# Hand-over of the split features (high and low parts) at the start of phase 1: which semaphores carry block 0 and which carry blocks 1 to 7

A Trainium2 kernel in raw Bass, reviewed for correctness before it was run.

## The reference

~~~python
import numpy as np
import jax
import jax.numpy as jnp
def _softmax(x, axis=-1):
    return jax.nn.softmax(x, axis=axis)
def _gelu(x):
    return jax.nn.gelu(x, approximate=True)
def _silu(x):
    return jax.nn.silu(x)
def _sigmoid(x):
    return jax.nn.sigmoid(x)
def _layernorm(x, axis=-1, eps=1e-05):
    m = jnp.mean(x, axis=axis, keepdims=True)
    v = jnp.var(x, axis=axis, keepdims=True)
    return (x - m) / jnp.sqrt(v + eps)
def _scatter_add(tgt, idx, src, axis=0):
    return tgt.at[idx].add(src)
def _segment_sum(src, seg, n):
    return jax.ops.segment_sum(src, seg, n)
kernel_name = 'mk_adj_resnorm_d2_adj_r2_e39ee8'
def setup_inputs(seed: int=0):
    np.random.seed(seed)
    _w = jnp.asarray
    def _rec_inputs():
        import jax
        import jax.numpy as jnp
        _gk = jax.random.key(seed)
        x = -0.000929 + 1 * jax.random.normal(jax.random.fold_in(_gk, 1), (4096, 128), jnp.float32)
        _a = jax.random.bernoulli(jax.random.fold_in(_gk, 2), 0.00195312, (4096, 4096))
        _a = jnp.logical_or(_a, jnp.swapaxes(_a, -1, -2))
        _a = jnp.logical_or(_a, jnp.eye(4096, dtype=bool))
        _af = _a.astype(jnp.float32)
        _af = _af * jax.random.uniform(jax.random.fold_in(_gk, 3), (4096, 4096), jnp.float32, 0.05, 5.41998)
        adj = _af
        return (x, adj)
    x, adj = _rec_inputs()
    def _L0_gnn_setup():
        import jax, jax.numpy as jnp
        import numpy as np
        IN_F, OUT_F = (128, 128)
        R, LEV, N = (2, 2, 4096)
        JD = (R - 1) * LEV + 1
        key = jax.random.key(seed)
        ks = jax.random.split(key, 7)
        x = jax.random.normal(ks[0], (N, IN_F), dtype=jnp.float32)
        d_list = jax.random.uniform(ks[1], (JD, N), dtype=jnp.float32)
        U = jax.random.normal(ks[2], (N, N), dtype=jnp.float32)
        Vt = jax.random.normal(ks[3], (N, N), dtype=jnp.float32)
        bound = float(np.sqrt(6.0 / (IN_F + OUT_F)))
        weight = jax.random.uniform(ks[4], (IN_F, OUT_F), dtype=jnp.float32, minval=-bound, maxval=bound)
        filt = jax.random.uniform(ks[5], (JD, N), dtype=jnp.float32, minval=0.9, maxval=1.1)
        bias = jnp.zeros((OUT_F,), dtype=jnp.float32)
        return {'x': x, 'd_list': d_list, 'U': U, 'Vt': Vt, 'weight': weight, 'filt': filt, 'bias': bias}
    _L0_gnn_all = _L0_gnn_setup()
    _L0_gnn_in = {k: v for k, v in _L0_gnn_all.items() if k in ('d_list', 'weight', 'filt', 'bias')}
    del _L0_gnn_all
    def _L1_gnn_setup():
        import jax, jax.numpy as jnp
        import numpy as np
        N = 8192
        IN_DIM = 128
        OUT_DIM = 128
        def _message(X, A, W):
            deg = jnp.sum(A, axis=1, keepdims=True)
            A_norm = A / jnp.where(deg > 0, deg, 1.0)
            return A_norm @ X @ W
        key = jax.random.key(seed)
        k1, k2, k3, k4 = jax.random.split(key, 4)
        X = jax.random.normal(k1, (N, IN_DIM), dtype=jnp.float32)
        A = jax.random.uniform(k2, (N, N), dtype=jnp.float32)
        W_in = jax.random.normal(k3, (IN_DIM, OUT_DIM), dtype=jnp.float32) / np.sqrt(IN_DIM)
        W_out = jax.random.normal(k4, (IN_DIM, OUT_DIM), dtype=jnp.float32) / np.sqrt(IN_DIM)
        return {'X': X, 'A': A, 'W_in': W_in, 'W_out': W_out}
    _L1_gnn_all = _L1_gnn_setup()
    _L1_gnn_in = {k: v for k, v in _L1_gnn_all.items() if k in ('W_in', 'W_out')}
    del _L1_gnn_all
    return {'x': x, 'adj': adj, 'L0_gnn_d_list': _L0_gnn_in['d_list'], 'L0_gnn_weight': _L0_gnn_in['weight'], 'L0_gnn_filt': _L0_gnn_in['filt'], 'L0_gnn_bias': _L0_gnn_in['bias'], 'L1_gnn_W_in': _L1_gnn_in['W_in'], 'L1_gnn_W_out': _L1_gnn_in['W_out']}
def reference(x, adj, L0_gnn_d_list, L0_gnn_weight, L0_gnn_filt, L0_gnn_bias, L1_gnn_W_in, L1_gnn_W_out):
    import jax
    import jax.numpy as jnp
    def _L0_gnn_ref(x, d_list, U, Vt, weight, filt, bias):
        import jax, jax.numpy as jnp
        import numpy as np
        IN_F, OUT_F = (128, 128)
        R, LEV, N = (2, 2, 4096)
        JD = (R - 1) * LEV + 1
        xw = x @ weight
        Vxw = Vt @ xw
        scale = jnp.sum(d_list * filt * d_list, axis=0)
        out = U @ (scale[:, None] * Vxw)
        return out + bias
    def _L1_gnn_ref(X, A, W_in, W_out):
        import jax, jax.numpy as jnp
        import numpy as np
        N = 8192
        IN_DIM = 128
        OUT_DIM = 128
        def _message(X, A, W):
            deg = jnp.sum(A, axis=1, keepdims=True)
            A_norm = A / jnp.where(deg > 0, deg, 1.0)
            return A_norm @ X @ W
        X_in = _message(X, A, W_in)
        X_out = _message(X, A.T, W_out)
        return X_in + X_out
    x = _layernorm(x + _L0_gnn_ref(x, L0_gnn_d_list, adj, adj, L0_gnn_weight, L0_gnn_filt, L0_gnn_bias), axis=-1)
    x = _layernorm(x + _L1_gnn_ref(x, adj, L1_gnn_W_in, L1_gnn_W_out), axis=-1)
    return x
_drawn_inputs = setup_inputs
def setup_inputs(seed=0):
    import zlib
    import numpy as np
    out = dict(_drawn_inputs(seed))
    spreads = {'L0_gnn_bias': (0.0, 0.1)}
    factors = {}
    for name, (base, spread) in spreads.items():
        noise = np.random.default_rng([zlib.crc32(name.encode()), seed]).standard_normal(out[name].shape)
        drawn = base * np.exp(spread * noise) if base else spread * noise
        out[name] = jnp.asarray(drawn.astype(out[name].dtype))
    for name, factor in factors.items():
        out[name] = (out[name] * factor).astype(out[name].dtype)
    return out
~~~

## The kernel before

This version failed with a semaphore race:

~~~text
SemaphoreRace: Activation (I-544) increments semaphore 141:x_hi_ready from 1 to 2 and is not ordered after DVE (I-1652)'s wait for it >= 1, which can be met by DVE (I-1650) (incremented it to 1) and also by this update: on hardware the wait may pass after either.
~~~

~~~python
from contextlib import ExitStack
import concourse.bass as bass
from concourse import mybir
F32 = mybir.dt.float32
F32R = mybir.dt.float32r
BF16 = mybir.dt.bfloat16
ALU = mybir.AluOpType
ACT = mybir.ActivationFunctionType
AX_X = mybir.AxisListType.X
P = 128
TPB = 4
BLK = P * TPB
RING = 6
EPS = 1e-5
LINE = 4 * BLK
WARM = 9
LEAD = 4
def graph_kernel(nc, x_t, adj_b, adjT_b, coef_t, W0, bias, W_in, W_out, ident_d, out):
    NB = adj_b.shape[0]
    NT = NB * TPB
    KD = coef_t.shape[2]
    HB = NB // 2
    lead = [(J, I) for J in range(NB - 2) for I in range(LEAD)]
    lead += [(J, I) for I in range(LEAD) for J in (NB - 2, NB - 1)]
    phase1 = lead + [((I + 1 + k) % NB, I) for I in range(LEAD, NB) for k in range(NB)]
    phase2 = []
    for I in range(NB - 2, -1, -1):
        both, alone = list(range(NB - 1, I, -1)), list(range(I + 1)) if I < LEAD else []
        while both or alone:
            if alone:
                phase2.append((alone.pop(0), I))
            if len(both) > 1 or not alone:
                phase2.append((both.pop(0), I))
    z2_rows = [[("z2", I, J) for J in range(HB, NB)] for I in range(NB)]
    y_rows = [[("y", J, I) for J in range(I + 1)] for I in range(NB)]
    rest = [("z2", I, J) for I in range(NB - 1, -1, -1) for J in range(HB)] + sum(z2_rows[:HB], [])
    for I in range(HB):
        rest += y_rows[I] + z2_rows[HB + I]
    rest += sum(y_rows[HB:], [])
    N1 = len(phase1)
    N2 = N1 + len(phase2)
    N4 = N2 + len(rest)
    chunks = phase1 + phase2 + [c[1:] for c in rest]
    is_z2 = [False] * N2 + [c[0] == "z2" for c in rest]
    last1 = [max(n for n in range(N1) if chunks[n][1] == I) for I in range(NB)]
    x_from = [min(n for n in range(N1) if chunks[n][0] == J) for J in range(NB)]
    HELD = [N1 - 4, N1 - 3, N1 - 2]
    first2 = {I: min(N1 + k for k, c in enumerate(phase2) if c[1] == I) for I in range(NB - 1)}
    last2 = {I: N1 + k for k, (J, I) in enumerate(phase2) if J == I + 1}
    last4 = [n for n in range(N2, N4) if not is_z2[n] and chunks[n][0] == chunks[n][1]]
    last_z2 = [max(n for n in range(N2, N4) if is_z2[n] and chunks[n][1] == J) for J in range(NB)]
    last_sum = [max(n for n in range(N2, N4) if is_z2[n] and chunks[n][0] // HB == k) for k in range(2)]
    w_out_at = {last_z2[J] + (3 + J - HB if J >= HB else 2): J for J in range(NB)}
    w_in_at = {last4[I] + 3: I for I in range(NB - 1)}
    assert not set(w_out_at) & set(w_in_at)
    NAT_H, NAT_Y = {}, {}
    for k, n in enumerate(sorted(list(w_out_at) + list(w_in_at))):
        if n in w_out_at:
            NAT_H[w_out_at[n]] = 2 * NB + k
        else:
            NAT_Y[w_in_at[n]] = 2 * NB + k
    NAT_Y[NB - 1] = 4 * NB - 1
    both = [n for n in range(N1, N2) if chunks[n][0] > chunks[n][1]]
    y_behind = {both[3]: both[:1]}
    for n in both[4:]:
        done = sum(len(m) for m in y_behind.values())
        many = 2 if n == both[6] else 1
        y_behind[n] = both[done:done + many]
    y_rest = both[sum(len(m) for m in y_behind.values()):]
    y_at = {m: n for n in y_behind for m in y_behind[n]}
    save_at = {I: y_at.get(last2[I], N2 + 1) + (2 if I > NB - 4 else 3) for I in range(NB - 1)}
    turn1 = {28: 0}
    for I in range(1, NB - 1):
        turn1[LEAD * NB + I if I < LEAD else last1[I] + 2] = I
    v_from = {n + 2: turn1[n] for n in turn1}
    v_from[N1 + 1] = NB - 1
    diag1 = {last1[I] + 4: I for I in range(LEAD, NB - 1)}
    def held(n):
        return chunks[n][1] >= LEAD and (chunks[n][0] == chunks[n][1] or n in HELD)
    rank = {}
    def ranked(n):
        rank[n] = len(rank) + 1
    for n in range(N1):
        if not held(n):
            ranked(n)
        if n in diag1:
            ranked(last1[diag1[n]])
    for n in HELD + [N1 - 1]:
        ranked(n)
    for n in range(N1, N2):
        if n not in both:
            ranked(n)
        for m in y_behind.get(n, []):
            ranked(m)
    for n in y_rest + list(range(N2, N4)):
        ranked(n)
    TILEWISE, HALVES = range(2), range(2, 4 * LEAD)
    parts = [TPB if n in TILEWISE else 2 if n < LEAD * NB else 1 for n in range(N4)]
    order = sorted(rank, key=rank.get)
    slot_of, landed, landings = [], [], [0] * RING
    for n in range(N4):
        slot = n if n < RING else slot_of[order[n - RING]]
        landings[slot] += 0 if n in TILEWISE else 16
        slot_of.append(slot)
        landed.append(landings[slot])
    def with_sums(n):
        J, I = chunks[n]
        return J <= I and I >= LEAD if n < N1 else n < N2 or is_z2[n]
    hi_at, lo_at = [], []
    hi_count = lo_count = 0
    for n in range(N4):
        hi_at.append([hi_count + (t if n < LEAD * NB or with_sums(n) else 0) + 1 for t in range(TPB)])
        lo_at.append([lo_count + t * parts[n] // TPB + 1 for t in range(TPB)])
        hi_count, lo_count = hi_at[n][-1], lo_at[n][-1]
    NAT_O = NB
    def o_saved(I):
        return 2 * NB - 1 - LEAD - I
    with ExitStack() as ctx:
        def sb(name, shape, dt=F32):
            return ctx.enter_context(nc.sbuf_tensor(name, shape, dt))
        def pb(name, banks):
            return ctx.enter_context(nc.psum_tensor(name, [P, banks, BLK], F32))
        def sem(name):
            return ctx.enter_context(nc.semaphore(name))
        CHUNK = 4 * TPB * BLK
        ring_at = nc.sbuf_top // LINE * LINE - 2 * RING * CHUNK
        raw, lo, hi = [], [], []
        for r in range(RING):
            at = ring_at + 2 * r * CHUNK
            raw.append(nc.alloc_sbuf_tensor_at(f"raw{r}", [P, TPB, BLK], F32, offset=at))
            lo.append(nc.alloc_sbuf_tensor_at(f"lo{r}", [P, TPB, BLK], F32R, offset=at))
            hi.append(nc.alloc_sbuf_tensor_at(f"hi{r}", [P, TPB, BLK], F32R, offset=at + CHUNK))
        pair_at = -(-nc.sbuf_base // LINE) * LINE
        sb("unused", [P, (pair_at - nc.sbuf_base) // 32 * 8])
        x_hi = sb("x_hi", [P, NT, P], F32R)
        x_lo = sb("x_lo", [P, NT, P], F32R)
        v_hi = sb("v_hi", [P, NT, P], F32R)
        v_lo = sb("v_lo", [P, NT, P], F32R)
        rows = sb("rows", [P, NT, P])
        part = sb("part", [P, NB - 1, BLK])
        turned = sb("turned", [P, 2, BLK])
        w0 = sb("w0", [P, P])
        w_in = sb("w_in", [P, P])
        w_out = sb("w_out", [P, P])
        ident = sb("ident", [P, P])
        bias_b = sb("bias_b", [P, P])
        coef = sb("coef", [P, 2, KD, NT])
        ctmp = sb("ctmp", [P, KD, NT])
        scale = sb("scale", [P, NT])
        sums = sb("sums", [P, 2, NT, NB])
        deg = sb("deg", [P, 2, NT])
        dtmp = sb("dtmp", [P, 3, NT])
        eps = sb("eps", [P, 1])
        stats = sb("stats", [P, TPB, 6])
        mv = sb("mv", [P, 2, TPB, 2])
        std = sb("std", [P, 2, TPB])
        rstd = sb("rstd", [P, 2, TPB])
        newt = sb("newt", [P, TPB])
        shift = sb("shift", [P, 2, TPB])
        warm = sb("warm", [P, BLK], BF16)
        assert nc.sbuf_base <= ring_at
        accA = pb("accA", 2)
        accB = pb("accB", 2)
        nat = pb("nat", 2)
        accC = pb("accC", 2)
        z_acc = [accA[:, 0], accA[:, 1], accC[:, 0], accC[:, 1]][:LEAD]
        z_acc += [accA[:, I % 2] for I in range(LEAD, NB)]
        z2_acc = [accC[:, 0], accC[:, 1], accB[:, 1], accB[:, 0]]
        s_x = [sem(f"x_loaded{b}") for b in range(NB)]
        s_small = sem("small_loaded")
        s_tile = [[sem(f"tile{t}_of_chunk{n}_loaded") for t in range(TPB)] for n in TILEWISE]
        s_half = [sem(f"first_half_loaded{r}") for r in range(RING)]
        s_raw = [sem(f"raw_loaded{r}") for r in range(RING)]
        s_st = sem("out_stored")
        s_warm = sem("warm_ready")
        s_hi = sem("hi_ready")
        s_pool = sem("pool_step")
        s_xlo = sem("x_lo_ready")
        s_sc = sem("scale_ready")
        s_tz = sem("turned_by_act")
        s_vhi = sem("v_hi_ready")
        s_ys = sem("y_part_saved")
        s_std = sem("deviation_ready")
        s_lh = sem("last_half_turned")
        s_out = sem("out_ready")
        s_xhi = sem("x_hi_ready")
        s_xlo0 = sem("x_lo_of_block_0_ready")
        s_lo = sem("lo_ready")
        s_v = sem("v_ready")
        s_os = sem("o_taken")
        s_ty = sem("turned_y_ready")
        s_nat = sem("nat_read")
        s_x1 = sem("x1_ready")
        s_var = sem("variance_ready")
        s_rs = sem("scale_shift_ready")
        s_fin = sem("last_tiles_ready")
        s_dve = sem("dve_step")
        s_rel = sem("chunks_released")
        s_z1 = sem("z_done")
        s_o = sem("o_done")
        s_n = sem("nat_filled")
        last_bank = [accB[:, 0], accB[:, 1], accC[:, 0], accC[:, 1]]
        small = [(w0[:], W0), (coef[:], coef_t), (ident[:], ident_d),
                 (bias_b[:], bias.rearrange("(a f) -> a f", a=1).broadcast_to([P, P])),
                 (w_out[:], W_out), (w_in[:], W_in)]
        block = ctx.enter_context(nc.Block())
        def block_of(I):
            return slice(TPB * I, TPB * I + TPB)
        def store(queue, I, tiles):
            lo_t, hi_t = TPB * I + tiles[0], TPB * I + tiles[-1] + 1
            queue.dma_start(out[P * lo_t:P * hi_t, :].rearrange("(t p) f -> p t f", p=P),
                            rows[:, lo_t:hi_t, :]).then_inc(s_st, 16)
        BY_ACT = [(0, 0), (0, 2), (1, 0)]
        def load_tile(queue, n, t):
            J, I = chunks[n]
            queue.dma_start(raw[slot_of[n]][:, t], adjT_b[J, I, :, t]).then_inc(s_tile[n][t], 16)
        @block.sync
        def _(sp):
            def load(n):
                if n >= RING:
                    sp.wait_ge(s_rel, n - RING + 1)
                a, b = chunks[n]
                src = adj_b if is_z2[n] else adjT_b
                slot = slot_of[n]
                if n in HALVES:
                    sp.dma_start(raw[slot][:, 0:2], src[a, b, :, 0:2]).then_inc(s_half[slot], 16)
                    sp.dma_start(raw[slot][:, 2:4], src[a, b, :, 2:4]).then_inc(s_raw[slot], 16)
                else:
                    sp.dma_start(raw[slot][:], src[a, b]).then_inc(s_raw[slot], 16)
            def load_x(b):
                sp.dma_start(rows[:, block_of(b)], x_t[:, block_of(b)]).then_inc(s_x[b], 16)
            load_x(0)
            for n in range(N4):
                for b in range(1, NB):
                    if n == x_from[b] - 1:
                        load_x(b)
                if n in TILEWISE:
                    for t in range(TPB):
                        if (n, t) not in BY_ACT:
                            load_tile(sp, n, t)
                else:
                    load(n)
                if n >= last1[0] - 9 and n - (last1[0] - 9) < len(small):
                    dst, src = small[n - (last1[0] - 9)]
                    sp.dma_start(dst, src).then_inc(s_small, 16)
                if n - 16 in last4:
                    r = last4.index(n - 16)
                    sp.wait_ge(s_out, r + 1)
                    store(sp, r, range(TPB))
            for r in range(NB - 1):
                if last4[r] + 16 >= N4:
                    sp.wait_ge(s_out, r + 1)
                    store(sp, r, range(TPB))
            sp.wait_ge(s_fin, 1)
            store(sp, NB - 1, range(0, 2))
            sp.wait_ge(s_st, 16 * (NB + 1))
        @block.scalar
        def _(act):
            def split(n):
                slot = slot_of[n]
                K, C = chunks[n]
                if n not in TILEWISE and n not in HALVES:
                    act.wait_ge(s_raw[slot], landed[n])
                if with_sums(n):
                    to = sums[:, 1 if is_z2[n] else 0]
                    for t in range(TPB):
                        nc.scalar.activation(hi[slot][:, t], raw[slot][:, t], ACT.Copy,
                                             accum_out=to[:, TPB * K + t, C:C + 1]).then_inc(s_hi, 1)
                elif n < LEAD * NB:
                    for t in range(TPB):
                        if n in TILEWISE:
                            act.wait_ge(s_tile[n][t], 16)
                        elif n in HALVES and t == 0:
                            act.wait_ge(s_half[slot], landed[n])
                        elif n in HALVES and t == 2:
                            act.wait_ge(s_raw[slot], landed[n])
                        nc.scalar.activation(hi[slot][:, t], raw[slot][:, t], ACT.Copy).then_inc(s_hi, 1)
                else:
                    nc.scalar.activation(hi[slot][:], raw[slot][:], ACT.Copy).then_inc(s_hi, 1)
            def turn_z(I):
                if I < LEAD:
                    act.wait_ge(s_rel, rank[last1[I]])
                else:
                    act.wait_ge(s_z1, I - LEAD + 1)
                if I >= 2:
                    act.wait_ge(s_n, I - 1)
                nc.scalar.activation(turned[:, I % 2], z_acc[I], ACT.Copy).then_inc(s_tz, 1)
            def v_first(I):
                if I == 0:
                    act.wait_ge(s_sc, 1)
                act.wait_ge(s_n, I + 1)
                for t in range(TPB):
                    row = TPB * I + t
                    last = nc.scalar.activation(v_hi[:, row], nat[:, I % 2, P * t:P * t + P], ACT.Identity,
                                                scale=scale[:, row:row + 1])
                last.then_inc(s_vhi, 1)
            def turn_h(J):
                act.wait_ge(s_rel, rank[last_z2[J]])
                act.wait_ge(s_n, NAT_H[J] - 1)
                nc.scalar.activation(turned[:, NAT_H[J] % 2], z2_acc[J % HB], ACT.Copy).then_inc(s_tz, 1)
            def save_y(I):
                act.wait_ge(s_rel, rank[last2[I]])
                act.wait_ge(s_os, o_saved(I))
                nc.scalar.activation(part[:, I], accA[:, I % 2], ACT.Copy).then_inc(s_ys, 1)
            def deviation(k):
                act.wait_ge(s_var, k + 1)
                nc.scalar.activation(std[:, k % 2], mv[:, k % 2, :, 1], ACT.Sqrt,
                                     bias=eps[:, 0:1]).then_inc(s_std, 1)
            def put_out(k, r, tiles):
                act.wait_ge(s_rs, k - NB + 1)
                for t in tiles:
                    row = TPB * r + t
                    last = nc.scalar.activation(rows[:, row], rows[:, row], ACT.Identity,
                                                bias=shift[:, k % 2, t:t + 1], scale=rstd[:, k % 2, t:t + 1])
                last.then_inc(s_out, 1)
            def x_first(b):
                act.wait_ge(s_x[b], 16)
                nc.scalar.activation(x_hi[:, block_of(b)], rows[:, block_of(b)], ACT.Copy).then_inc(s_xhi, 1)
            for n, t in BY_ACT:
                load_tile(nc.scalar, n, t)
            for n in range(N4):
                for b in range(1, NB):
                    if n == x_from[b] - 1:
                        x_first(b)
                split(n)
                if n in turn1:
                    turn_z(turn1[n])
                if n == N1:
                    turn_z(NB - 1)
                if n in v_from:
                    v_first(v_from[n])
                for I in range(NB - 1, -1, -1):
                    if n == (N1 + 4 if I == NB - 1 else last2[I] + (5 if I == NB - 2 else 4)):
                        deviation(NB - 1 - I)
                for I in range(NB - 2, -1, -1):
                    if n == save_at[I]:
                        save_y(I)
                if n - 1 in w_out_at:
                    turn_h(w_out_at[n - 1])
                for r in range(NB - 1):
                    if n == last4[r] + 8:
                        deviation(NB + r)
                for r in range(NB - 1):
                    if n == min(last4[r] + 10, N4 - 1):
                        put_out(NB + r, r, range(TPB))
            act.wait_ge(s_rel, rank[N4 - 1])
            act.wait_ge(s_n, NAT_Y[NB - 1] - 1)
            for at in (slice(0, P), slice(P, 4 * P)):
                nc.scalar.activation(turned[:, 1, at], accA[:, 1, at], ACT.Copy).then_inc(s_lh, 1)
            deviation(2 * NB - 1)
            act.wait_ge(s_fin, 2)
            store(nc.scalar, NB - 1, range(2, 4))
        @block.gpsimd
        def _(pool):
            for b in range(1, NB):
                pool.wait_ge(s_xhi, b + 1)
                nc.gpsimd.tensor_tensor(x_lo[:, block_of(b)], rows[:, block_of(b)], x_hi[:, block_of(b)],
                                        ALU.subtract).then_inc(s_xlo, 1)
            pool.wait_ge(s_small, 16 * len(small))
            nc.gpsimd.tensor_tensor(ctmp[:], coef[:, 0], coef[:, 1], ALU.mult).then_inc(s_pool, 1)
            pool.wait_ge(s_pool, 1)
            nc.gpsimd.tensor_tensor(ctmp[:], ctmp[:], coef[:, 0], ALU.mult).then_inc(s_pool, 1)
            pool.wait_ge(s_pool, 2)
            for k in range(1, KD):
                to = s_sc if k == KD - 1 else s_pool
                first = ctmp[:, 0] if k == 1 else scale[:]
                nc.gpsimd.tensor_tensor(scale[:], first, ctmp[:, k], ALU.add).then_inc(to, 1)
                if k < KD - 1:
                    pool.wait_ge(s_pool, k + 2)
        @block.vector
        def _(dve):
            steps = [0]
            def then(ins):
                steps[0] += 1
                ins.then_inc(s_dve, 1)
                dve.wait_ge(s_dve, steps[0])
            def low(n):
                slot = slot_of[n]
                size = TPB // parts[n]
                for k in range(parts[n]):
                    at = slice(size * k, size * (k + 1))
                    dve.wait_ge(s_hi, hi_at[n][size * (k + 1) - 1])
                    nc.vector.tensor_tensor(lo[slot][:, at], raw[slot][:, at], hi[slot][:, at],
                                            ALU.subtract).then_inc(s_lo, 1)
            def x_start():
                dve.wait_ge(s_x[0], 16)
                nc.vector.tensor_copy(x_hi[:, block_of(0)], rows[:, block_of(0)]).then_inc(s_xhi, 1)
                dve.wait_ge(s_xhi, 1)
                nc.vector.tensor_tensor(x_lo[:, block_of(0)], rows[:, block_of(0)], x_hi[:, block_of(0)],
                                        ALU.subtract).then_inc(s_xlo0, 1)
            def inverse(k, at):
                a, b, c = dtmp[:, 0, at], dtmp[:, 1, at], dtmp[:, 2, at]
                then(nc.vector.tensor_reduce(a, sums[:, k, at], AX_X, ALU.add))
                then(nc.vector.tensor_scalar(b, a, 0.0, None, ALU.is_gt))
                then(nc.vector.tensor_tensor(c, a, b, ALU.mult))
                then(nc.vector.tensor_scalar(b, b, -1.0, 1.0, ALU.mult, ALU.add))
                then(nc.vector.tensor_tensor(a, b, c, ALU.add))
                then(nc.vector.reciprocal(deg[:, k, at], a))
            def biased(b):
                dve.wait_ge(s_xlo, NB - 1)
                for t in range(TPB * b, TPB * b + TPB):
                    last = nc.vector.tensor_tensor(rows[:, t], rows[:, t], bias_b[:], ALU.add)
                then(last)
            def v_block(I):
                dve.wait_ge(s_vhi, I + 1)
                for t in range(TPB):
                    row = TPB * I + t
                    last = nc.vector.scalar_tensor_tensor(v_lo[:, row], nat[:, I % 2, P * t:P * t + P],
                                                          scale[:, row:row + 1], v_hi[:, row], ALU.mult, ALU.subtract)
                last.then_inc(s_v, 1)
            def o_part(I):
                dve.wait_ge(s_rel, rank[last1[I]])
                nc.vector.tensor_copy(part[:, I], accB[:, I % 2]).then_inc(s_os, 1)
            def o_sum(I):
                u = 2 * NB - 1 - I
                dve.wait_ge(s_n, u - 1)
                if I == NB - 1:
                    dve.wait_ge(s_v, NB)
                    dve.wait_ge(s_rel, rank[N1 - 1])
                else:
                    dve.wait_ge(s_o, NB - 1 - I)
                if I < LEAD or I == NB - 1:
                    nc.vector.tensor_copy(turned[:, u % 2], accB[:, I % 2]).then_inc(s_os, 1)
                    return
                dve.wait_ge(s_os, o_saved(I) - 1)
                nc.vector.tensor_tensor(turned[:, u % 2], accB[:, I % 2], part[:, I], ALU.add).then_inc(s_os, 1)
            def moments(k, I, tiles):
                for t in tiles:
                    last = nc.vector.bn_stats(stats[:, t], rows[:, TPB * I + t])
                then(last)
                for t in tiles:
                    last = nc.vector.bn_aggr(mv[:, k % 2, t], stats[:, t])
                last.then_inc(s_var, 1)
            def inverse_std(k):
                dve.wait_ge(s_std, k + 1)
                r, var, q = rstd[:, k % 2], mv[:, k % 2, :, 1], newt[:]
                then(nc.vector.reciprocal(r, std[:, k % 2]))
                then(nc.vector.scalar_tensor_tensor(q, var, EPS, r, ALU.add, ALU.mult))
                then(nc.vector.scalar_tensor_tensor(q, q, -0.5, r, ALU.mult, ALU.mult))
                then(nc.vector.scalar_tensor_tensor(r, q, 1.5, r, ALU.add, ALU.mult))
            def x1_block(I):
                k = NB - 1 - I
                dve.wait_ge(s_n, NAT_O + k + 1)
                nc.vector.tensor_tensor(rows[:, block_of(I)], nat[:, k % 2].rearrange("p (t f) -> p t f", t=TPB),
                                        rows[:, block_of(I)], ALU.add).then_inc(s_nat, 1)
                dve.wait_ge(s_nat, k + 1)
                moments(k, I, range(TPB))
            def x1_parts(I):
                k = NB - 1 - I
                inverse_std(k)
                for t in range(TPB):
                    last = nc.vector.tensor_scalar(rows[:, TPB * I + t], rows[:, TPB * I + t], mv[:, k % 2, t, 0:1],
                                                   rstd[:, k % 2, t:t + 1], ALU.subtract, ALU.mult)
                then(last)
                then(nc.vector.tensor_copy(x_hi[:, block_of(I)], rows[:, block_of(I)]))
                nc.vector.tensor_tensor(x_lo[:, block_of(I)], rows[:, block_of(I)], x_hi[:, block_of(I)],
                                        ALU.subtract).then_inc(s_x1, 1)
            def h_block(J):
                dve.wait_ge(s_n, NAT_H[J] + 1)
                dve.wait_ge(s_x1, NB)
                for t in range(TPB * J, TPB * J + TPB):
                    last = nc.vector.scalar_tensor_tensor(rows[:, t], nat[:, NAT_H[J] % 2, P * (t % TPB):P * (t % TPB) + P],
                                                          deg[:, 0, t:t + 1], rows[:, t], ALU.mult, ALU.add)
                last.then_inc(s_nat, 1)
            def y_sum(r):
                dve.wait_ge(s_rel, rank[last4[r]])
                dve.wait_ge(s_n, NAT_Y[r] - 1)
                nc.vector.tensor_tensor(turned[:, NAT_Y[r] % 2], accA[:, r % 2], part[:, r], ALU.add).then_inc(s_ty, 1)
            def update(r, t, bank):
                row = TPB * r + t
                return nc.vector.scalar_tensor_tensor(rows[:, row], bank[:, P * t:P * t + P], deg[:, 1, row:row + 1],
                                                      rows[:, row], ALU.mult, ALU.add)
            def out_block(k, r):
                e = NAT_Y[r]
                if k >= NB + 2:
                    dve.wait_ge(s_out, k - NB - 1)
                dve.wait_ge(s_n, e + 1)
                for t in range(TPB):
                    last = update(r, t, nat[:, e % 2])
                last.then_inc(s_nat, 1)
                dve.wait_ge(s_nat, e + 1 - NB)
                moments(k, r, range(TPB))
            def out_scale(k):
                inverse_std(k)
                nc.vector.scalar_tensor_tensor(shift[:, k % 2], mv[:, k % 2, :, 0], -1.0, rstd[:, k % 2],
                                               ALU.mult, ALU.mult).then_inc(s_rs, 1)
            nc.vector.memset(warm[:], 0.0).then_inc(s_warm, 1)
            then(nc.vector.memset(eps[:], EPS))
            for n in range(N4):
                if n == 0:
                    x_start()
                low(n)
                if n in v_from and n < N1:
                    v_block(v_from[n])
                for I in range(NB - 1):
                    if n == last1[I] + 7 and I >= LEAD:
                        o_part(I)
                if n >= 40 and (n - 40) % 3 == 0 and (n - 40) // 3 < NB:
                    biased((n - 40) // 3)
                if n == N1:
                    v_block(NB - 1)
                if n == N1 + 2:
                    o_sum(NB - 1)
                if n == N1 + 3:
                    x1_block(NB - 1)
                    o_sum(NB - 2)
                    x1_parts(NB - 1)
                if n == N1 + 4:
                    x1_block(NB - 2)
                if n == N1 + 5:
                    x1_parts(NB - 2)
                for I in range(NB - 3, -1, -1):
                    if n == last2[I] + (3 if I == NB - 3 else 2):
                        o_sum(I)
                    if n == last2[I] + 4:
                        x1_block(I)
                        x1_parts(I)
                if n == N2:
                    inverse(0, slice(0, NT))
                if n - 3 in w_out_at:
                    h_block(w_out_at[n - 3])
                for k in range(2):
                    if n == last_sum[k] + 1:
                        inverse(1, slice(HB * TPB * k, HB * TPB * (k + 1)))
                for r in range(NB - 1):
                    if n == last4[r] + 8:
                        out_scale(NB + r)
                    if n == last4[r] + 6:
                        out_block(NB + r, r)
                    if n == last4[r] + 3:
                        y_sum(r)
            r = NB - 1
            k = NB + r
            dve.wait_ge(s_out, k - NB - 1)
            for t in range(TPB):
                dve.wait_ge(s_n, NAT_Y[r] + t + 1)
                last = update(r, t, last_bank[t])
            then(last)
            moments(k, r, range(TPB))
            inverse_std(k)
            for t in range(TPB):
                row = TPB * r + t
                last = nc.vector.tensor_scalar(rows[:, row], rows[:, row], mv[:, k % 2, t, 0:1],
                                               rstd[:, k % 2, t:t + 1], ALU.subtract, ALU.mult)
                if t % 2:
                    last.then_inc(s_fin, 1)
        @block.tensor
        def _(pe):
            def product(acc, r_hi, r_lo, K, n, first, last):
                h, l = hi[slot_of[n]], lo[slot_of[n]]
                def by_hi(t):
                    if t == 0 or hi_at[n][t] > hi_at[n][t - 1]:
                        pe.wait_ge(s_hi, hi_at[n][t])
                    nc.tensor.matmul(acc, r_hi[:, TPB * K + t], h[:, t], start=(first and t == 0), stop=False)
                    if n == 0 and t == 0:
                        pe.wait_ge(s_xlo0, 1)
                    elif n in x_from and t == 0:
                        pe.wait_ge(s_xlo, K)
                    nc.tensor.matmul(acc, r_lo[:, TPB * K + t], h[:, t], start=False, stop=False)
                def by_lo(t):
                    if t == 0 or lo_at[n][t] > lo_at[n][t - 1]:
                        pe.wait_ge(s_lo, lo_at[n][t])
                    return nc.tensor.matmul(acc, r_hi[:, TPB * K + t], l[:, t], start=False,
                                            stop=(last and t == TPB - 1))
                early = n in TILEWISE
                for t in range(TPB):
                    by_hi(t)
                    if early and t:
                        by_lo(t - 1)
                for t in range(TPB - 1 if early else 0, TPB):
                    mm = by_lo(t)
                return mm
            def room(e):
                if 2 <= e < NB + 2:
                    pe.wait_ge(s_v, e - 1)
                elif e >= NB + 2:
                    pe.wait_ge(s_nat, e - NB - 1)
            def by_rows(e, w):
                room(e)
                for t in range(TPB):
                    to = slice(P * t, P * t + P)
                    mm = nc.tensor.matmul(nat[:, e % 2, to], turned[:, e % 2, to], w[:], start=True, stop=True)
                mm.then_inc(s_n, 1)
            def transposes(e):
                room(e)
                for t in range(TPB):
                    to = slice(P * t, P * t + P)
                    mm = nc.tensor.transpose(nat[:, e % 2, to], turned[:, e % 2, to], ident[:])
                mm.then_inc(s_n, 1)
            def turn_z(I):
                pe.wait_ge(s_tz, I + 1)
                if I == 0:
                    pe.wait_ge(s_small, 16 * len(small))
                by_rows(I, w0)
            def turn_o(I):
                pe.wait_ge(s_os, o_saved(I))
                transposes(NAT_O + NB - 1 - I)
            def o_product(n, first, last):
                J, I = chunks[n]
                pe.wait_ge(s_v, J + 1)
                return product(accB[:, I % 2], v_hi, v_lo, J, n, first, last)
            def o_first(n):
                J, I = chunks[n]
                if J == 0 and I >= LEAD + 2:
                    pe.wait_ge(s_os, I - LEAD - 1)
                return o_product(n, J == 0, J == I)
            def y_product(n):
                J, I = chunks[n]
                pe.wait_ge(s_x1, NB - J)
                if J == NB - 1:
                    pe.wait_ge(s_tz, NB)
                    if I <= NB - 4:
                        pe.wait_ge(s_ys, NB - 3 - I)
                product(accA[:, I % 2], x_hi, x_lo, J, n, J == NB - 1, J == I + 1).then_inc(s_rel, 1)
            pe.wait_ge(s_warm, 1)
            for _ in range(WARM):
                nc.tensor.matmul(accB[:, 0], warm[:, 0:P], warm[:], start=True, stop=True)
            for n in range(N1):
                J, I = chunks[n]
                if n in x_from:
                    pe.wait_ge(s_xhi, J + 1)
                first = J == ((I + 1) % NB if I >= LEAD else 0)
                if first and I >= LEAD:
                    pe.wait_ge(s_tz, I - 1 if I - 2 >= LEAD else I % 2 + 1)
                mm = product(z_acc[I], x_hi, x_lo, J, n, first, n == last1[I])
                if I < LEAD or J > I:
                    mm.then_inc(s_rel, 1)
                elif J == I:
                    mm.then_inc(s_z1, 1)
                elif n not in HELD:
                    o_first(n).then_inc(s_rel, 1)
                if n in turn1:
                    turn_z(turn1[n])
                if n in diag1:
                    o_first(last1[diag1[n]]).then_inc(s_rel, 1)
            o_first(HELD[0]).then_inc(s_rel, 1)
            turn_z(NB - 1)
            o_first(HELD[1]).then_inc(s_rel, 1)
            o_first(HELD[2]).then_inc(s_rel, 1)
            o_first(N1 - 1).then_inc(s_rel, 1)
            for n in range(N1, N2):
                J, I = chunks[n]
                if n == first2[I]:
                    pe.wait_ge(s_os, o_saved(I + 2))
                mm = o_product(n, n == first2[I], n == last2[I])
                if n == last2[I]:
                    mm.then_inc(s_o, 1)
                elif J <= I:
                    mm.then_inc(s_rel, 1)
                if n == N1:
                    turn_o(NB - 1)
                for m in y_behind.get(n, []):
                    y_product(m)
                if n == N1 + 3:
                    turn_o(NB - 2)
                for I in range(NB - 3, 0, -1):
                    if n == last2[I] + (3 if I == NB - 3 else 2):
                        turn_o(I)
            for m in y_rest[:-1]:
                y_product(m)
            turn_o(0)
            y_product(y_rest[-1])
            for n in range(N2, N4):
                if is_z2[n]:
                    I, J = chunks[n]
                    pe.wait_ge(s_x1, NB - I)
                    first = I == (NB - 1 if J < HB else 0)
                    if first and J in (HB - 2, HB - 1):
                        pe.wait_ge(s_os, o_saved(HB - 1 - J))
                    elif first and J >= HB:
                        pe.wait_ge(s_tz, NB + J - HB + 1)
                    product(z2_acc[J % HB], x_hi, x_lo, I, n, first, n == last_z2[J]).then_inc(s_rel, 1)
                else:
                    J, I = chunks[n]
                    if J == 0 and I < 2:
                        pe.wait_ge(s_ys, NB - 1)
                    elif J == 0:
                        pe.wait_ge(s_ty, I - 1)
                    product(accA[:, I % 2], x_hi, x_lo, J, n, J == 0, J == I).then_inc(s_rel, 1)
                if n in w_out_at:
                    J = w_out_at[n]
                    pe.wait_ge(s_tz, NB + J + 1)
                    by_rows(NAT_H[J], w_out)
                if n in w_in_at:
                    I = w_in_at[n]
                    pe.wait_ge(s_ty, I + 1)
                    by_rows(NAT_Y[I], w_in)
            for t in range(TPB):
                to = slice(P * t, P * t + P)
                pe.wait_ge(s_lh, 1 if t == 0 else 2)
                nc.tensor.matmul(last_bank[t][:, to], turned[:, 1, to], w_in[:], start=True,
                                 stop=True).then_inc(s_n, 1)
def kernel(x, adj, L0_gnn_d_list, L0_gnn_weight, L0_gnn_filt, L0_gnn_bias, L1_gnn_W_in, L1_gnn_W_out):
    import numpy as np
    import concourse.bacc as bacc
    from concourse import mybir
    from concourse.bass_utils import run_bass_kernel_spmd
    x, adj = np.asarray(x), np.asarray(adj)
    N, F = x.shape
    NB, NT = N // BLK, N // P
    levels = [np.asarray(a).reshape(-1, NT, P).transpose(2, 0, 1) for a in (L0_gnn_d_list, L0_gnn_filt)]
    arrays = {
        "x_t": x.reshape(NT, P, F).transpose(1, 0, 2),
        "adj_b": adj.reshape(NB, TPB, P, NB, BLK).transpose(0, 3, 2, 1, 4),
        "adjT_b": adj.reshape(NB, BLK, NB, TPB, P).transpose(2, 0, 4, 3, 1),
        "coef_t": np.stack(levels, axis=1),
        "W0": np.asarray(L0_gnn_weight),
        "bias": np.asarray(L0_gnn_bias),
        "W_in": np.asarray(L1_gnn_W_in),
        "W_out": np.asarray(L1_gnn_W_out),
        "ident": np.eye(P, dtype=np.float32),
    }
    nc = bacc.Bacc("TRN2", target_bir_lowering=False, num_devices=1)
    named, args = {}, []
    for name, a in arrays.items():
        named[f"in_{name}"] = np.ascontiguousarray(a)
        args.append(nc.dram_tensor(f"in_{name}", a.shape, mybir.dt.from_np(a.dtype), kind="ExternalInput").ap())
    args.append(nc.dram_tensor("out", (N, F), mybir.dt.float32, kind="ExternalOutput").ap())
    graph_kernel(nc, *args)
    return run_bass_kernel_spmd(nc, [named], core_ids=[0]).results[0]["out"]
~~~

## The change

The kernel splits x into a rounded float32r part and a remainder so that fp32 products can run as three float32r matmuls. Block 0 is split on the Vector engine so that the first product starts early, while blocks 1 to 7 are split by ScalarE and GpSimd. This version gives block 0 its own semaphore, `s_x0`, counting first the high and then the low part. `s_xhi` is left to ScalarE alone, and its waiters count from block 1.

~~~diff
--- before.py
+++ after.py
@@ -172,8 +172,9 @@
         s_half = [sem(f"first_half_loaded{r}") for r in range(RING)]
         s_raw = [sem(f"raw_loaded{r}") for r in range(RING)]
         s_st = sem("out_stored")
         s_warm = sem("warm_ready")
+        s_xhi = sem("x_hi_ready")
         s_hi = sem("hi_ready")
         s_pool = sem("pool_step")
         s_xlo = sem("x_lo_ready")
         s_sc = sem("scale_ready")
@@ -182,10 +183,9 @@
         s_ys = sem("y_part_saved")
         s_std = sem("deviation_ready")
         s_lh = sem("last_half_turned")
         s_out = sem("out_ready")
-        s_xhi = sem("x_hi_ready")
-        s_xlo0 = sem("x_lo_of_block_0_ready")
+        s_x0 = sem("parts_of_x_block_0_ready")
         s_lo = sem("lo_ready")
         s_v = sem("v_ready")
         s_os = sem("o_taken")
         s_ty = sem("turned_y_ready")
@@ -352,9 +352,9 @@
             store(nc.scalar, NB - 1, range(2, 4))
         @block.gpsimd
         def _(pool):
             for b in range(1, NB):
-                pool.wait_ge(s_xhi, b + 1)
+                pool.wait_ge(s_xhi, b)
                 nc.gpsimd.tensor_tensor(x_lo[:, block_of(b)], rows[:, block_of(b)], x_hi[:, block_of(b)],
                                         ALU.subtract).then_inc(s_xlo, 1)
             pool.wait_ge(s_small, 16 * len(small))
             nc.gpsimd.tensor_tensor(ctmp[:], coef[:, 0], coef[:, 1], ALU.mult).then_inc(s_pool, 1)
@@ -383,12 +383,12 @@
                     nc.vector.tensor_tensor(lo[slot][:, at], raw[slot][:, at], hi[slot][:, at],
                                             ALU.subtract).then_inc(s_lo, 1)
             def x_start():
                 dve.wait_ge(s_x[0], 16)
-                nc.vector.tensor_copy(x_hi[:, block_of(0)], rows[:, block_of(0)]).then_inc(s_xhi, 1)
-                dve.wait_ge(s_xhi, 1)
+                nc.vector.tensor_copy(x_hi[:, block_of(0)], rows[:, block_of(0)]).then_inc(s_x0, 1)
+                dve.wait_ge(s_x0, 1)
                 nc.vector.tensor_tensor(x_lo[:, block_of(0)], rows[:, block_of(0)], x_hi[:, block_of(0)],
-                                        ALU.subtract).then_inc(s_xlo0, 1)
+                                        ALU.subtract).then_inc(s_x0, 1)
             def inverse(k, at):
                 a, b, c = dtmp[:, 0, at], dtmp[:, 1, at], dtmp[:, 2, at]
                 then(nc.vector.tensor_reduce(a, sums[:, k, at], AX_X, ALU.add))
                 then(nc.vector.tensor_scalar(b, a, 0.0, None, ALU.is_gt))
@@ -552,9 +552,9 @@
                     if t == 0 or hi_at[n][t] > hi_at[n][t - 1]:
                         pe.wait_ge(s_hi, hi_at[n][t])
                     nc.tensor.matmul(acc, r_hi[:, TPB * K + t], h[:, t], start=(first and t == 0), stop=False)
                     if n == 0 and t == 0:
-                        pe.wait_ge(s_xlo0, 1)
+                        pe.wait_ge(s_x0, 2)
                     elif n in x_from and t == 0:
                         pe.wait_ge(s_xlo, K)
                     nc.tensor.matmul(acc, r_lo[:, TPB * K + t], h[:, t], start=False, stop=False)
                 def by_lo(t):
@@ -616,10 +616,12 @@
             for _ in range(WARM):
                 nc.tensor.matmul(accB[:, 0], warm[:, 0:P], warm[:], start=True, stop=True)
             for n in range(N1):
                 J, I = chunks[n]
-                if n in x_from:
-                    pe.wait_ge(s_xhi, J + 1)
+                if n == 0:
+                    pe.wait_ge(s_x0, 1)
+                elif n in x_from:
+                    pe.wait_ge(s_xhi, J)
                 first = J == ((I + 1) % NB if I >= LEAD else 0)
                 if first and I >= LEAD:
                     pe.wait_ge(s_tz, I - 1 if I - 2 >= LEAD else I % 2 + 1)
                 mm = product(z_acc[I], x_hi, x_lo, J, n, first, n == last1[I])
~~~

## The check

The check is the build for the chip, then a run in the instruction-level simulator with its race detector on. The run must end, and the outputs must be finite and agree with the reference within bounds. The ways it can end:

A. it passes
B. a data race: two accesses to the same memory (SBUF, PSUM or DRAM) that nothing orders, a PSUM bank conflict among them
C. a semaphore race: a wait that different increments can meet, or an increment or clear that is not ordered with a wait and can change what the wait sees
D. deadlock or hang: instructions wait on each other for ever, whether the build finds the cycle, the simulator stops, or the run times out
E. NaN or inf turns up in an output or on the way
F. wrong values: finite, but they differ from the reference by more than the check allows
G. a read of memory that was never written or still holds another tile's data, or an access out of bounds
H. the build refuses the kernel: no space, an operand or instruction that the hardware rules do not allow, or a check of the builder such as low-precision accumulation
I. the chip stops the program with an error

## The review, before the run

Sizes: NB=8, NT=32, HB=4, KD=3, N1=64, N2=102, N4=202. `x_from` is [0,4,8,12,16,20,24,25].

**The changed semaphores.** `s_xhi` is now incremented only by ACT in `x_first(b)`, in order b=1..7, at n=3,7,11,15,19,23,24. It therefore stands at b after block b.
- GpSimd waits `s_xhi, b` and PE waits `s_xhi, J`. Both ask for exactly the increment that wrote their block.
- The old reported pair, a DVE increment to 1 beside an unordered ACT increment to 2, no longer shares a semaphore.

`s_x0` is incremented only by DVE: to 1 by the copy, to 2 by the subtract, with `dve.wait_ge(s_x0, 1)` between them.
- PE waits for 1 before the first `r_hi` matmul and for 2 before the first `r_lo` matmul.
- The second increment is not ordered after PE's wait for 1. It is ordered after the first increment, so passing that wait always proves the copy is done.
- `s_hi`, `s_rel` and `s_n` already use this one-producer running count. ACT moves `s_hi` on during chunk 0 in the same way, and the earlier report did not object.
- This pair deserves the least trust, because it rests on how the detector treats increments from one engine.

No use of `s_xlo0` remains. `s_xlo` still counts 1..7 from GpSimd, matching `pe.wait_ge(s_xlo, K)` and `biased`'s wait for NB-1.

**Start-up deadlock.** DVE runs the memsets, then `x_start`, which needs only `load_x(0)`, the first SP DMA. It then runs `low(0)`. ACT issues its three tiles before `split(0)`. At n=4 PE needs `s_xhi`>=1 and `s_xlo`>=1; ACT supplies the first at n=3 before `split(3)`, and GpSimd follows. There is no cycle.

**rows and x_lo of block 0.** `biased(0)` at n=40 overwrites rows that `x_start` reads. DVE has by then passed `v_block(0)` at n=30, which descends through ACT from PE's wait for `s_x0`>=2. The same chain orders `bias_b`, since `s_sc` follows GpSimd's `s_small`>=96.

**Ring.** Load n waits for `n - RING + 1` releases, and `slot_of` uses `order[n-RING]`. PE's releases match `rank`:
- Diagonals 39, 47, 55 are released after 43, 51, 59, then 60, 61, 62, 63.
- In phase 2, 64 is released behind 67, 65 behind 68, 66 behind 69, and 67 and 68 behind 71.
- `y_rest` is [100, 101]. Load 70 waits for chunk 64, which needs only chunks through 67.

`lo` overlays `raw` element for element. Reloads follow PE's release, which follows the ACT and DVE reads. `landed` agrees for `s_half` and `s_raw`, since tilewise chunks add 0 to both.

**PSUM.**
- `z_acc[4]` and `z_acc[5]` wait for `s_tz` 1 and 2; `z_acc[6]` and `z_acc[7]` wait for 5 and 6.
- accB in phase 2 waits `o_saved(I+2)`, with counts 3..11.
- `room(e)` asks `s_nat`>=e-9, the consumer of e-2. DVE consumes in e order: H0-H3 are 16-19, Y0-Y3 are 20-23, H4-H7 are 24-27, Y4-Y6 are 28-30.
- The last four matmuls raise `s_n` to 32..35, matching DVE's `NAT_Y[r] + t + 1`.
- On the Trainium skill's PSUM page a starting matmul clears flags across its bank. The four `by_rows` results are single matmuls on disjoint columns, so nothing partial is lost.

**Late handshakes.** `turn_o(0)` needs DVE at n=103; loads 102 and 103 need chunks 96 and 97, released after 98 and 99. `save_y` runs at 69, 71, 76, 84, 92, 99, 106, ahead of its `s_ys` waiters. Stores total nine, giving 144, which is SP's final wait.

**Numerics and initialisation.** `sums` is filled for all the block pairs that an `inverse` reads before that `inverse`; column sums scale W_out and row sums scale W_in. The float32r copy on DVE is the operation `x1_parts` also uses. Variance has EPS added.

**Build.** No tile or operand shape changes; one semaphore replaces another, and the preceding version already built and ran.

Chances: A 88%, B 3%, C 4%, D 2%, E 0.5%, F 1%, G 0.5%, H 0.5%, I 0.5%.
Forecast: A

## The result

The version passed the check. It also gave the right result on a Trainium2 chip.

## Why

The version before the change failed on one semaphore. `s_xhi` was raised by two engines: DVE for block 0 and ScalarE for blocks 1 to 7. Nothing ordered ScalarE's `x_first(1)` after DVE's copy. Either increment could therefore meet DVE's wait for 1, and that wait guards the read of `x_hi` for block 0. The kernel after the change differs only in the diff, and it passed both the check and a run on a chip.

**One producer per semaphore.** `s_xhi` is now raised only by ScalarE, in `x_first(b)`. With `x_from` = [0, 4, 8, 12, 16, 20, 24, 25], the calls fall at n = 3, 7, 11, 15, 19, 23 and 24, in the order b = 1 to 7. The count equals b once block b is written. `pool.wait_ge(s_xhi, b)` and `pe.wait_ge(s_xhi, J)` each ask for exactly that count.

Had GpSimd kept `b + 1`, its trip b = 7 would wait for 8, and only seven increments exist. On PE, which reaches block 7 at n = 25, the wait for `s_xlo` 7 would then never be met. Keeping `J + 1` on PE would stall it at n = 25 directly. Neither was run.

**Block 0.** DVE raises `s_x0` to 1 with the copy and to 2 with the subtract, and `dve.wait_ge(s_x0, 1)` stands between them. The second increment cannot come before the first, so PE's wait for 1 proves that `x_hi` is written. PE's wait for 2 proves that `x_lo` is written.

The wait between the two DVE instructions is needed. The Trainium skill's page "VectorE: DVE Perf Modes" reports stale reads when one DVE instruction reads what the previous one wrote with no semaphore between. Dropping it, or letting PE wait for 1 before the `r_lo` product, would leave a read unordered against its write. Neither was run.

**The branch for n = 0.** The list `x_from` contains 0, and J is 0 there. Without `if n == 0:`, the shifted count would become `pe.wait_ge(s_xhi, 0)`, which holds at once and protects nothing. The same shape appears in `by_hi`, where n = 0 takes `s_x0` and the others take `s_xlo, K`. Products of phase 2 and later cannot enter these branches, since every member of `x_from` is at most 25.

**Start-up order.** In code order DVE runs `x_start` before `low(0)`, and it needs only `load_x(0)`, the first DMA that SP issues. ScalarE's `x_first(1)` stands before its `split(3)`, and PE needs block 1 only at n = 4. GpSimd's first trip depends only on `x_first(1)`. No engine stands behind something that waits for it.

**Later overwrite of the rows.** `biased(0)` at n = 40 writes the rows that `x_start` read. It comes after `v_block(0)` at n = 30 on the same engine. That step waits on ScalarE, which waits on PE's `by_rows(0)`, and PE issued that after its wait for `s_x0` 2. For the blocks split on GpSimd, `dve.wait_ge(s_xlo, NB - 1)` does the same work.

**Not settled.** No run leaves out a single hunk, so the evidence does not show which edits were each necessary. Moving the declaration of `s_xhi` above `s_hi` has no effect visible in the code. The size of the numerical error is not shown, only that it was within the bounds. The ring and PSUM counts are untouched by the diff, and the pass supports them only as a whole.

## On a chip

A simulator pass does not show how the engines' relative timing falls out on silicon; the Trainium skill's PSUM page says that overlapping accesses by two engines to one bank and quadrant raise an error there and can return wrong data. The recorded result says that this version gave the right result on a Trainium2 chip. How many runs that covers, and at what margin, is not shown.

## The review in hindsight

The forecast was right. The step that decided it was the count for each producer: "`s_xhi` is now incremented only by ACT in `x_first(b)`, in order b=1..7", matched against both waiters, and then the argument that the second `s_x0` increment is ordered after the first. That separates a harmless later increment from one that can meet the wait early, which is the distinction the earlier report turned on.

One support was weaker than it read. "the earlier report did not object" treats a report that names one pair as clearing `s_hi`; a report on one race need not list others. The order of increments within DVE, fixed by `dve.wait_ge(s_x0, 1)`, carries the argument without it.

"the preceding version already built and ran" holds for the build, where the review uses it, and shows no more. That version ended in a race report, so a run to the end, and with it the late counts and the values, had not been shown. The review's own counts for the ring and the late handshakes were therefore needed. One count in its PSUM list is off: `o_saved(I + 2)` for I = 6 down to 0 gives 3 to 9, not "3..11"; the forecast does not rest on it.

## What to carry to other kernels

When two engines increment one counting semaphore with nothing ordering them and either increment can meet a wait, one cure is to give each engine its own semaphore. Then recount every waiter, including the last trip, against the increments that remain. A later increment cannot meet an earlier `wait_ge` too soon when it is ordered after the increment that wait needs, as with two steps of one engine separated by a wait; check that order for each wait. When a count is shifted down by one, look for a waiter whose new threshold is zero, because that wait protects nothing.
